# A change to a kernel

A Trainium2 kernel in raw Bass. Each change is traced through the code before it is run; then its result is given, and at the end why.

## The inputs

From the reference program:

~~~python
kernel_name = 'mk_decoder_postln_d1_seqx_r4_a7bde1'
~~~

The reference program's inputs, by name, type and shape:

~~~text
x: float32 [16, 100, 256]
ctx_1024: float32 [16, 361, 256]
L0_attn_Wq: float32 [256, 256]
L0_attn_bq: float32 [256]
L0_attn_Wk: float32 [256, 256]
L0_attn_bk: float32 [256]
L0_attn_Wv: float32 [256, 256]
L0_attn_bv: float32 [256]
L0_attn_Wo: float32 [256, 256]
L0_attn_bo: float32 [256]
L0_attn_Wd: float32 [64, 64]
L0_attn_bd: float32 [64]
L0_attn_Wg: float32 [64, 256]
L0_attn_bg: float32 [64]
L0_attn_Wgp: float32 [256, 64]
L0_attn_bgp: float32 [256]
L0_xattn_Wq: float32 [256, 256]
L0_xattn_bq: float32 [256]
L0_xattn_Wkv: float32 [256, 512]
L0_xattn_bkv: float32 [512]
L0_xattn_Wout: float32 [256, 256]
L0_xattn_bout: float32 [256]
L0_ffn_W_r: float32 [256, 256]
L0_ffn_W_k: float32 [256, 256]
L0_ffn_W_v: float32 [256, 256]
L0_ffn_mu_r: float32 [256]
L0_ffn_mu_k: float32 [256]
~~~

## The kernel

This version passes the check below. Parts that the changes do not touch are left out, as marked.

~~~python
import concourse.bass as bass
from concourse import mybir
from contextlib import ExitStack
F32 = mybir.dt.float32
F32R = mybir.dt.float32r
ACT = mybir.ActivationFunctionType
ALU = mybir.AluOpType
AX = mybir.AxisListType
B, S, D, SC = 16, 100, 256, 361
P = 128
C = D // P
SCP = SC + 1
H1, DH1 = 8, 32
HC1 = P // DH1
TOPK = max(int(S * 0.1), 1)
GATE = H1 * H1
H2, DH2 = 16, 16
NG = H2 // 2
KC = [(0, 128), (128, 128), (256, SC - 256)]
VW = 32
STACK = 3 * C
EPS = 1e-5
SCALE1 = float(DH1) ** -0.5
SCALE2 = float(DH2) ** -0.5
QSW = NG * 2 * S + 56
UNITS = 6
NPT = 3
SLOTS = 6
W_NAMES = ["q1", "k1", "v1", "o1", "q2", "k2", "v2", "o2", "r", "k", "v"]
VEC = {n: i for i, n in enumerate(
    ["bq1_0", "bq1_1", "bk1_0", "bk1_1", "bq2_0", "bq2_1", "bk2_0", "bk2_1",
     "mur_0", "mur_1", "muk_0", "muk_1", "bgp_0", "bgp_1", "bd", "bg"])}
NVEC = len(VEC)
ROWS = ["bv1", "bo1", "bv2", "bo2"]
def decoder_layer(nc, x, xT, ctxT, wpack, vecs, rows, wd, wg, wgp, consts, out):
    es = ExitStack()
    with es:
        def sb(name, shape, dt=F32):
            return es.enter_context(nc.sbuf_tensor(name, shape, dt))
        def sem(name):
            return es.enter_context(nc.semaphore(name))
        def two(make, name, *a):
            return [make(f"{name}{i}", *a) for i in range(2)]
        bank = [es.enter_context(nc.psum_tensor(f"bank{i}", [P, 512], F32)) for i in range(8)]
        w = sb("w", [P, len(W_NAMES), C, D])
        W = {n: w[:, i] for i, n in enumerate(W_NAMES)}
# ... lines 47 to 57 left out
        ROW = {n: rowb[:, i] for i, n in enumerate(ROWS)}
        mhalf = sb("mhalf", [P, 1])
        wkh, wkl, wvh, wvl = (sb(n, [P, C, D], F32R) for n in ("wkh", "wkl", "wvh", "wvl"))
        def v(name):
            return vec[:, VEC[name]:VEC[name] + 1]
# ... lines 63 to 83 left out
        p1 = two(sb, "p1", [S, H1, S])
        den1 = sb("den1", [S, H1])
        rden1 = two(sb, "rden1", [S, H1])
# ... lines 87 to 155 left out
        e1_ok, p1_ok, rden1_ok, pn_ok = (sem(n) for n in ("e1_ok", "p1_ok", "rden1_ok", "pn_ok"))
        pT_ps, pT_sb = sem("pT_ps"), sem("pT_sb")
        aT_ps, aT_sb = sem("aT_ps"), sem("aT_sb")
        d_ps, dmix_ok, mix_ok = sem("d_ps"), sem("dmix_ok"), sem("mix_ok")
        y1_ps, xbo_ok = sem("y1_ps"), sem("xbo_ok")
        ln1, ve1, rstd1 = sem("ln1"), sem("ve1"), sem("rstd1")
        x1T_ps, x1T_sb = sem("x1T_ps"), sem("x1T_sb")
# ... lines 163 to 189 left out
        N_W = 7
        def carry(eng):
            eng.sem_inc(carried, 1)
        block = es.enter_context(nc.Block())
        @block.sync
        def _(sp):
# ... lines 196 to 203 left out
            def load_x(b, par, reused):
                if reused:
                    sp.wait_ge(xbo_ok, b - 1)
                    carry(sp)
                sp.dma_start(xin[par][:], x[bass.ds(b, 1)].rearrange("a s d -> (a s) d")).then_inc(x_in[par], 16)
# ... lines 209 to 215 left out
            def stack_k(b, par, free):
                if free:
                    sp.wait_ge(pv_ok, 2 * UNITS * (b - 1))
                    carry(sp)
                for c in range(C):
                    sp.wait_ge(kl_ok, C * b + c + 1)
                    carry(sp)
                    for copy, src in enumerate((kh, kh, kl)):
                        sp.dma_start(ks[par][32 * copy:32 * copy + 32, 4 * c:4 * c + 4, :].bitcast(F32),
                                     src[:, c, :].bitcast(F32)).then_inc(ks_in[par], 16)
            def stack_q(b, par, free):
                if free:
                    sp.wait_ge(pv_ok, 2 * UNITS * (b - 1))
                    carry(sp)
                sp.wait_ge(ql_ok, b + 1)
                carry(sp)
                qv = qst[par][:, 0:NG * 2 * S].bitcast(F32).rearrange("p (c j q) -> p c j q", c=C, j=4)
                for c in range(C):
                    for copy, src in enumerate((qh, ql, qh)):
                        sp.dma_start(qv[32 * copy:32 * copy + 32, c],
                                     src[:, c].bitcast(F32).rearrange("p t q -> p (t q)")).then_inc(qs_in[par], 16)
            def max_row(b, par, half):
                sp.wait_ge(mrow_ok, 2 * b + half + 1)
                carry(sp)
                sp.dma_start(qst[par][96:97, half * 8 * S:(half + 1) * 8 * S].bitcast(F32)
                             .rearrange("p (h q) -> p h q", h=8), mrow[half][:].bitcast(F32)).then_inc(m_in[half], 16)
            def store(b, par):
                sp.wait_ge(ln3, 4 * (b + 1))
                carry(sp)
                sp.dma_start(out[bass.ds(b, 1)].rearrange("a s d -> (a s) d"), x3[par][:]).then_inc(out_done[par], 16)
            def load_ctx(b, par):
                sp.wait_ge(ctxl_ok, b - 1)
                carry(sp)
                sp.dma_start(ctxf[par][:], ctxT[bass.ds(b, 1)].rearrange("a p c s -> (a p) c s")
                             ).then_inc(ctx_in[par], 16)
            def window(b, par, prev2=True, nxt=True, nxt3=True):
                reused = not (isinstance(b, int) and b == 0)
                max_row(b, par, 0)
                if nxt:
                    stack_k(b + 1, 1 - par, reused)
                if prev2:
                    store(b - 2, par)
                if nxt:
                    stack_q(b + 1, 1 - par, reused)
                max_row(b, par, 1)
                if nxt3:
                    load_ctx(b + 3, 1 - par)
# ... lines 263 to 267 left out
            window(1, 1, prev2=False)
            with sp.Fori(0, (B - 6) // 2) as i:
                for k in range(2):
                    window(2 * i + 2 + k, k)
            window(B - 4, 0)
            window(B - 3, 1, nxt3=False)
            window(B - 2, 0, nxt3=False)
            window(B - 1, 1, nxt=False, nxt3=False)
            store(B - 2, 0)
            store(B - 1, 1)
# ... lines 278 to 280 left out
        def _(pool):
            pool.memset(ones_row[:], 1.0).then_inc(ones_ok, 1)
            pool.memset(mhalf[:], -0.5)
            def fetch_x(b, par, first):
                if first:
                    pool.wait_ge(xT_in, 16)
                else:
                    pool.wait_ge(v_ps, b - 1)
                pool.tensor_copy(xTb[par][:], xT_all[:, :, bass.ds(b * S, S)]).then_inc(xTb_ok, 1)
            def prepare_x(b, par, first):
                pool.wait_ge(x_in[par], 16 * (b // 2) + 16 if isinstance(b, int) else 8 * (b - par) + 16)
                if not first:
                    pool.wait_ge(ln1, 4 * (b - 2) + 1)
                pool.wait_ge(rows_ok, 2)
                pool.tensor_tensor(xbo[par][:], xin[par][:], ROW["bo1"][0:S], ALU.add).then_inc(xbo_ok, 1)
                if not first:
                    pool.wait_ge(mix_ok, b - 1)
                pool.wait_ge(gate_ok, C)
                pool.tensor_copy(gb[par][:], gate_all[:, :, bass.ds(b, 1)].rearrange("p c a -> p (c a)")
                                 ).then_inc(gb_ok, 1)
            def spread_keys(b, first):
                pool.wait_ge(qk_sb, 2 * C * (b + 1))
                if not first:
                    pool.wait_ge(s_ps, b)
                for c in range(C):
                    last = pool.tensor_tensor(kbd[:, c], kt[:, c:c + 1, :].broadcast_to([P, HC1, S]),
                                              quad_mask.rearrange("p (j a) -> p j a", a=1).broadcast_to([P, HC1, S]),
                                              ALU.mult)
                last.then_inc(kbd_ok, 1)
            def inv_std(n, ln, at, ve_s, rstd_s):
                pool.wait_ge(ln, at)
                carry(pool)
                pool.tensor_scalar(ve[:], mv[:, 1:2], EPS, None, ALU.add).then_inc(ve_s, 1)
                pool.wait_ge(ve_s, n + 1)
                pool.tensor_tensor(rstd[:], ve[:], mhalf[0:S], ALU.pow).then_inc(rstd_s, 1)
            def normalise(b, par):
                pool.wait_ge(rden1_ok, b + 1)
                pool.tensor_tensor(p1[par][:], p1[par][:],
                                   rden1[par][:].rearrange("p (h a) -> p h a", a=1).broadcast_to([S, H1, S]),
                                   ALU.mult).then_inc(pn_ok, 1)
            def s_window(b, par, prev=True, nxt=True):
                if nxt:
                    spread_keys(b + 1, False)
                if prev:
                    inv_std(b - 1, ln1, 4 * (b - 1) + 3, ve1, rstd1)
                normalise(b, par)
                if nxt:
                    prepare_x(b + 1, 1 - par, isinstance(b, int) and b == 0)
            fetch_x(0, 0, True)
            fetch_x(1, 1, True)
            prepare_x(0, 0, True)
            spread_keys(0, True)
            def s_full(b, par):
                s_window(b, par)
                fetch_x(b + 2, par, False)
            s_window(0, 0, prev=False)
            fetch_x(2, 0, False)
            with pool.Fori(0, (B - 4) // 2) as i:
                for k in range(2):
                    s_full(2 * i + 1 + k, (1 + k) % 2)
            s_full(B - 3, 1)
            s_window(B - 2, 0)
            s_window(B - 1, 1, nxt=False)
            inv_std(B - 1, ln1, 4 * (B - 1) + 3, ve1, rstd1)
            def ctx_low(b, par, first):
                pool.wait_ge(ctxh_ok, b + 1)
                pool.tensor_tensor(ctxl[:], ctxf[par][:], ctxh[:].bitcast(F32), ALU.subtract).then_inc(ctxl_ok, 1)
            def q_split(b, first):
                pool.wait_ge(qf_ok, b + 1)
                if not first:
                    pool.wait_ge(ql_ok, b)
                    pool.wait_ge(qh_ok, b)
                for c in range(C):
                    last = pool.tensor_tensor(qm[:, c], qf[:, c:c + 1, :].broadcast_to([P, 2, S]),
                                              pair_mask.rearrange("p (t a) -> p t a", a=1).broadcast_to([P, 2, S]),
                                              ALU.mult)
                last.then_inc(qm_ok, 1)
                pool.wait_ge(qm_ok, b + 1)
                pool.wait_ge(qh_ok, b + 1)
                pool.tensor_tensor(ql[:], qm[:], qh[:].bitcast(F32), ALU.subtract).then_inc(ql_ok, 1)
            def residual2(b, first):
                if not first:
                    pool.wait_ge(ln2, 4 * (b - 1) + 1)
                pool.tensor_tensor(xres[:], x1_all[:, bass.ds(b * D, D)], ROW["bo2"][0:S], ALU.add
                                   ).then_inc(xres_ok, 1)
            def x_window(b, par, prev=True, prev2=True, nxt=True, nxt2=True):
                if prev2:
                    n = b - 2
                    pool.wait_ge(x2T_ok, n + 1)
                    pool.wait_ge(xrk_ok, n) if not (isinstance(b, int) and b == 2) else None
                    pool.tensor_tensor(dx[:], x2T[:, :, 1:1 + S], x2T[:, :, 0:S], ALU.subtract).then_inc(dx_ok, 1)
                    pool.wait_ge(kr_ok, n + 1)
                    pool.tensor_tensor(ka[:], kr[:], kr[:], ALU.mult).then_inc(ka_ok, 1)
                    inv_std(n, ln3, 4 * n + 3, ve3, rstd3)
                if nxt:
                    q_split(b + 1, False)
                if prev:
                    residual2(b - 1, isinstance(b, int) and b == 1)
                    inv_std(b - 1, ln2, 4 * (b - 1) + 3, ve2, rstd2)
                if nxt2:
                    ctx_low(b + 2, par, False)
            def x_tail(n):
                pool.wait_ge(x2T_ok, n + 1)
                pool.wait_ge(xrk_ok, n)
                pool.tensor_tensor(dx[:], x2T[:, :, 1:1 + S], x2T[:, :, 0:S], ALU.subtract).then_inc(dx_ok, 1)
                pool.wait_ge(kr_ok, n + 1)
                pool.tensor_tensor(ka[:], kr[:], kr[:], ALU.mult).then_inc(ka_ok, 1)
                inv_std(n, ln3, 4 * n + 3, ve3, rstd3)
            pool.wait_ge(ln1, 4 * B)
            ctx_low(0, 0, True)
            q_split(0, True)
# ... lines 392 to 406 left out
        def _(act):
# ... lines 408 to 417 left out
            for c in range(C):
                act.activation(gate_all[:, c], bank[3][:, c * B:(c + 1) * B], ACT.Identity, bias=v(f"bgp_{c}")
                               ).then_inc(gate_ok, 1)
            def evac_qk(b, first):
                act.wait_ge(qk_ps, b + 1)
                if not first:
                    act.wait_ge(s_ps, b)
                    act.wait_ge(kbd_ok, b)
                for n, (dst, name) in enumerate(((qs, "bq1"), (kt, "bk1"))):
                    for c in range(C):
                        k = (n * C + c) * S
                        act.activation(dst[:, c], b_qk[:, k:k + S], ACT.Identity, bias=v(f"{name}_{c}")
                                       ).then_inc(qk_sb, 1)
            def evac_scores(b, par, first):
                for c in range(C):
                    act.wait_ge(s_ps, b + 1)
                    if not first:
                        act.wait_ge(p1_ok, b - 1)
                    act.activation(s_sb[par][:, HC1 * c:HC1 * c + HC1].rearrange("p h k -> p (h k)"),
                                   b_s[c][0:S, 0:HC1 * S], ACT.Copy).then_inc(s_ok, 1)
            def exps1(b, par, heads, first):
                act.wait_ge(negm_ok, b + 1)
                if not first:
                    act.wait_ge(p1_ok, b)
                for h in heads:
                    act.activation(e1[:, h], s_sb[par][:, h], ACT.Exp, bias=negm1[:, h:h + 1], scale=SCALE1
                                   ).then_inc(e1_ok, 1)
            def evac_pT(b, k, first):
                act.wait_ge(pT_ps, 2 * b + k + 1)
                if not first:
                    act.wait_ge(aT_ps, b)
                act.activation(pT1[:, HC1 * k:HC1 * k + HC1].rearrange("p h k -> p (h k)"),
                               b_pT[0:S, 0:HC1 * S], ACT.Copy).then_inc(pT_sb, 1)
            def evac_aT(b, first):
                act.wait_ge(aT_ps, b + 1)
                if not first:
                    act.wait_ge(mix_ok, b)
                act.activation(aT[:].rearrange("p c q -> p (c q)"), b_aT[:, 0:C * S], ACT.Copy).then_inc(aT_sb, 1)
            def evac_x1T(b):
                act.wait_ge(x1T_ps, b + 1)
                act.activation(x1T_all[:, :, bass.ds(b * S, S)], b_aT[:, 0:C * S].rearrange("p (c q) -> p c q", c=C),
                               ACT.Copy).then_inc(x1T_sb, 1)
            def s_window(b, par, prev=True, prev_first=False, nxt=True, first=False):
                if prev:
                    evac_pT(b - 1, 0, prev_first)
                    evac_pT(b - 1, 1, prev_first)
                exps1(b, par, range(H1), first)
                if nxt:
                    evac_qk(b + 1, False)
                if prev:
                    evac_aT(b - 1, prev_first)
                if nxt:
                    evac_scores(b + 1, 1 - par, isinstance(b, int) and b == 0)
                if prev:
                    evac_x1T(b - 1)
            evac_qk(0, True)
            evac_scores(0, 0, True)
            s_window(0, 0, prev=False, first=True)
            s_window(1, 1, prev_first=True)
            with act.Fori(0, (B - 4) // 2) as i:
                for k in range(2):
                    s_window(2 * i + 2 + k, k)
            s_window(B - 2, 0)
            s_window(B - 1, 1, nxt=False)
            evac_pT(B - 1, 0, False)
            evac_pT(B - 1, 1, False)
            evac_aT(B - 1, False)
            evac_x1T(B - 1)
            def k_high(b, par_prev, c, first):
                act.wait_ge(k_ps, C * b + c + 1)
                if not first and c == 0:
                    act.wait_ge(ks_in[par_prev], 16 * STACK * stacked(b - 1))
                act.activation(kh[:, c], b_m[c][:, 0:SCP], ACT.Identity, bias=v(f"bk2_{c}")).then_inc(kh_ok, 1)
            def stacked(b):
                return b // 2 + 1 if isinstance(b, int) else b // 2 + 1
            def q_full(b, first):
                act.wait_ge(q_ps, b + 1)
                if not first:
                    act.wait_ge(qm_ok, b)
                for c in range(C):
                    last = act.activation(qf[:, c], b_m[1][:, c * S:(c + 1) * S], ACT.Identity, bias=v(f"bq2_{c}"))
                last.then_inc(qf_ok, 1)
            def exp2(b, u, no_slot_wait=False):
                n = 2 * UNITS * b + u
                rows_n = KC[u % 3][1]
                act.wait_ge(t_ps, n + 1)
                if not no_slot_wait:
                    act.wait_ge(pv_ok, n - SLOTS + 1)
                act.activation(pe2[0:rows_n, u % SLOTS],
                               b_t[u % NPT][0:rows_n].rearrange("p (g q) -> p g q", g=2)[:, :, 0:2 * S],
                               ACT.Exp, scale=SCALE2).then_inc(exp_ok, 1)
            def neg_max(b, half, first):
                act.wait_ge(mT_ps, 2 * b + half + 1)
                if not first:
                    act.wait_ge(m_in[half], 16 * b)
                act.activation(mrow[half][:], b_m[0][0:8, 0:S], ACT.Copy, scale=-1.0).then_inc(mrow_ok, 1)
            def out_T(b, first):
                act.wait_ge(pv_ok, 2 * UNITS * (b + 1))
                if not first:
                    act.wait_ge(ot_ps, b)
                act.activation(oT[:].rearrange("p h q -> p (h q)"), b_o[:, 0:4 * S], ACT.Copy).then_inc(oT_ok, 1)
            def att_T(b, first):
                act.wait_ge(at_ps, b + 1)
                if not first:
                    act.wait_ge(y2_ps, b)
                act.activation(attT[:].rearrange("p c q -> p (c q)"), b_m[0][:, 0:C * S], ACT.Copy).then_inc(attT_ok, 1)
            def ffn_T(n, first):
                act.wait_ge(x2T_ps, n + 1)
                if first:
                    act.wait_ge(zeroed, 1)
                else:
                    act.wait_ge(xrk_ok, n)
                act.activation(x2T[:, :, 1:1 + S], b_m[0][:, 0:C * S].rearrange("p (c q) -> p c q", c=C),
                               ACT.Copy).then_inc(x2T_ok, 1)
            def ffn_rk(n, first):
                act.wait_ge(r_ps, n + 1)
                if not first:
                    act.wait_ge(sg_ok, n)
                act.activation(th[:], b_m[1][0:S, 0:D], ACT.Tanh, scale=0.5).then_inc(th_ok, 1)
                act.wait_ge(kf_ps, n + 1)
                if not first:
                    act.wait_ge(ka_ok, n)
                act.activation(kr[:].rearrange("p c q -> p (c q)"), b_m[0][:, 0:C * S], ACT.Relu).then_inc(kr_ok, 1)
            def x_window(b, par, prev=True, prev2=True, nxt=True):
                small = isinstance(b, int)
                if nxt:
# ... lines 544 to 574 left out
            x_window(3, 1)
            with act.Fori(0, (B - 6) // 2) as i:
                for k in range(2):
                    x_window(2 * i + 4 + k, k)
# ... lines 579 to 589 left out
        def _(pe):
# ... lines 591 to 605 left out
            pe.wait_ge(gate_ok, C)
            def project(b, par, first):
                if not first:
                    pe.wait_ge(qk_sb, 2 * C * b)
                pe.wait_ge(xTb_ok, b + 1)
                for n, name in enumerate(("q1", "k1")):
                    for c in range(C):
                        o = b_qk[:, (n * C + c) * S:(n * C + c + 1) * S]
                        for i in range(C):
                            last = pe.matmul(o, W[name][:, i, c * P:(c + 1) * P], xTb[par][:, i],
                                             start=(i == 0), stop=(i == C - 1))
                last.then_inc(qk_ps, 1)
                if not first:
                    pe.wait_ge(v_sb, b)
                for i in range(C):
                    last = pe.matmul(b_v[0:S, 0:D], xTb[par][:, i], W["v1"][:, i], start=(i == 0), stop=(i == C - 1))
                last.then_inc(v_ps, 1)
            def scores(b, par, first):
                pe.wait_ge(qk_sb, 2 * C * (b + 1))
                pe.wait_ge(kbd_ok, b + 1)
                if not first:
                    pe.wait_ge(s_ok, 2 * b)
                for c in range(C):
                    last = pe.matmul(b_s[c][0:S, 0:HC1 * S], qs[:, c], kbd[:, c].rearrange("p h k -> p (h k)"),
                                     start=True, stop=True)
                last.then_inc(s_ps, 1)
            def turn_probs(b, par, k, first):
                pe.wait_ge(pn_ok, b + 1)
                if not first:
                    pe.wait_ge(pT_sb, 2 * b + k)
                for h in range(HC1 * k, HC1 * k + HC1):
                    last = pe.transpose(b_pT[0:S, (h % HC1) * S:(h % HC1 + 1) * S], p1[par][:, h], ident[0:S, 0:S])
                last.then_inc(pT_ps, 1)
            def mix_values(b, par, first):
                pe.wait_ge(pT_sb, 2 * b + 2)
                pe.wait_ge(v_sb, b + 1)
                if not first:
                    pe.wait_ge(x1T_sb, b)
                for h in range(H1):
                    j, c = h % HC1, h // HC1
                    last = pe.matmul(b_aT[DH1 * j:DH1 * (j + 1), c * S:(c + 1) * S],
                                     v1[par][:, DH1 * h:DH1 * (h + 1)], pT1[:, h], start=True, stop=True)
                last.then_inc(aT_ps, 1)
            def distil(b, first):
                pe.wait_ge(aT_sb, b + 1)
                if not first:
                    pe.wait_ge(dmix_ok, b)
                pe.matmul(b_d[:, 0:C * S], wd_sb[:], aT[:].rearrange("p c q -> p (c q)"), start=True, stop=True
                          ).then_inc(d_ps, 1)
            def out1(b, first):
                pe.wait_ge(mix_ok, b + 1)
                if not first:
                    pe.wait_ge(ln1, 4 * (b - 1) + 1)
                for c in range(C):
                    last = pe.matmul(b_y[0:S, 0:D], mixT[:, c], W["o1"][:, c], start=(c == 0), stop=(c == C - 1))
                last.then_inc(y1_ps, 1)
            def turn_x1(b):
                pe.wait_ge(ln1, 4 * (b + 1))
                for c in range(C):
                    last = pe.transpose(b_aT[:, c * S:(c + 1) * S], x1b[:, c * P:(c + 1) * P], ident[0:S, 0:S])
                last.then_inc(x1T_ps, 1)
            def s_window(b, par, prev=True, prev_first=False, nxt=True):
                q = 1 - par
                if prev:
                    turn_probs(b - 1, q, 0, prev_first)
                if nxt:
                    project(b + 1, q, False)
                if prev:
                    turn_probs(b - 1, q, 1, False)
                    mix_values(b - 1, q, prev_first)
                if nxt:
                    scores(b + 1, q, False)
                if prev:
                    distil(b - 1, prev_first)
                    out1(b - 1, prev_first)
                    turn_x1(b - 1)
            project(0, 0, True)
            scores(0, 0, True)
            s_window(0, 0, prev=False)
            s_window(1, 1, prev_first=True)
            with pe.Fori(0, (B - 4) // 2) as i:
                for k in range(2):
                    s_window(2 * i + 2 + k, k)
            s_window(B - 2, 0)
            s_window(B - 1, 1, nxt=False)
            turn_probs(B - 1, 1, 0, False)
            turn_probs(B - 1, 1, 1, False)
            mix_values(B - 1, 1, False)
            distil(B - 1, False)
            out1(B - 1, False)
            turn_x1(B - 1)
            def split_product(o, pairs):
                todo = [(a, m) for wh, wl, xh, xl in pairs for a, m in ((wh, xh), (wh, xl), (wl, xh))]
                for n, (a, m) in enumerate(todo):
                    last = pe.matmul(o, a, m, start=(n == 0), stop=(n == len(todo) - 1))
                return last
            def proj_k(b, c, wait):
                if c == 0:
                    pe.wait_ge(ctxl_ok, b + 1)
                for s_, n_ in wait:
                    pe.wait_ge(s_, n_)
                co = slice(c * P, (c + 1) * P)
                split_product(b_m[c][:, 0:SCP], [(wkh[:, i, co], wkl[:, i, co], ctxh[:, i], ctxl[:, i])
                                                 for i in range(C)]).then_inc(k_ps, 1)
            def proj_v(b, part, wait):
                for s_, n_ in wait:
                    pe.wait_ge(s_, n_)
                for kc in ((0, 1), (2,))[part]:
                    k0, n = KC[kc]
                    o = b_m[part][0:n, (kc % 2) * D:(kc % 2 + 1) * D]
                    last = split_product(o, [(ctxh[:, i, k0:k0 + n], ctxl[:, i, k0:k0 + n], wvh[:, i], wvl[:, i])
                                             for i in range(C)])
                last.then_inc(v2_ps, 1)
            def head_max(b, par, h, first=False):
                n = H2 * b + h
                if h == 0:
                    pe.wait_ge(ks_in[par], 16 * STACK * (b // 2 + 1))
                    pe.wait_ge(qs_in[par], 16 * STACK * (b // 2 + 1))
                if not (first and h < 2):
                    pe.wait_ge(max_ok, n - 1)
                pe.matmul(b_max[h % 2][0:S, 0:SCP], qst[par][0:96, h * S:(h + 1) * S], ks[par][0:96, h // 2, :],
                          start=True, stop=True).then_inc(max_ps, 1)
            def turn_max(b, par, half, wait):
                pe.wait_ge(max_ok, H2 * b + 8 * half + 8)
                for s_, n_ in wait:
                    pe.wait_ge(s_, n_)
                pe.transpose(b_m[0][0:8, 0:S], m2[par][:, 8 * half:8 * half + 8], ident[0:S, 0:S]).then_inc(mT_ps, 1)
            def t_unit(b, par, u, first=False):
                n = 2 * UNITS * b + u
                gp, (k0, kn) = u // 3, KC[u % 3]
                if u % UNITS == 0:
                    pe.wait_ge(m_in[u // UNITS], 16 * (b + 1))
                if not (first and u < NPT):
                    pe.wait_ge(exp_ok, n - NPT + 1)
                for i in range(2):
                    g = 2 * gp + i
                    last = pe.matmul(b_t[u % NPT][0:kn, i * D:(i + 1) * D], ks[par][:, g, k0:k0 + kn],
                                     qst[par][:, g * 2 * S:g * 2 * S + D], start=True, stop=True)
                last.then_inc(t_ps, 1)
# ... lines 745 to 758 left out
            def proj_q(b, wait):
                for s_, n_ in wait:
                    pe.wait_ge(s_, n_)
                for c in range(C):
                    for i in range(C):
                        last = pe.matmul(b_m[1][:, c * S:(c + 1) * S], W["q2"][:, i, c * P:(c + 1) * P],
                                         x1T_all[:, i, bass.ds(b * S, S)], start=(i == 0), stop=(i == C - 1))
                last.then_inc(q_ps, 1)
            def turn_out(b, wait):
                pe.wait_ge(oT_ok, b + 1)
                for s_, n_ in wait:
                    pe.wait_ge(s_, n_)
                for k in range(4):
                    last = pe.transpose(b_m[0][0:S, k * P:(k + 1) * P], oT[:, k], ident)
                last.then_inc(ot_ps, 1)
            def turn_att(b):
                pe.wait_ge(att_ok, b + 1)
                av = att[:].rearrange("p h d -> p (h d)")
                for c in range(C):
                    last = pe.transpose(b_m[0][:, c * S:(c + 1) * S], av[:, c * P:(c + 1) * P], ident[0:S, 0:S])
                last.then_inc(at_ps, 1)
            def out2(b, wait):
                pe.wait_ge(attT_ok, b + 1)
                for s_, n_ in wait:
                    pe.wait_ge(s_, n_)
                for c in range(C):
                    last = pe.matmul(b_m[1][0:S, 0:D], attT[:, c], W["o2"][:, c], start=(c == 0), stop=(c == C - 1))
                last.then_inc(y2_ps, 1)
            def turn_x2(n, wait):
                pe.wait_ge(ln2, 4 * (n + 1))
                for s_, n_ in wait:
                    pe.wait_ge(s_, n_)
                for c in range(C):
                    last = pe.transpose(b_m[0][:, c * S:(c + 1) * S], x2[:, c * P:(c + 1) * P], ident[0:S, 0:S])
                last.then_inc(x2T_ps, 1)
            def ffn_in(n, wait):
                pe.wait_ge(xrk_ok, n + 1)
                for s_, n_ in wait:
                    pe.wait_ge(s_, n_)
                for i in range(C):
                    last = pe.matmul(b_m[1][0:S, 0:D], xr[:, i], W["r"][:, i], start=(i == 0), stop=(i == C - 1))
                last.then_inc(r_ps, 1)
                for c in range(C):
                    for i in range(C):
                        last = pe.matmul(b_m[0][:, c * S:(c + 1) * S], W["k"][:, i, c * P:(c + 1) * P], xk[:, i],
                                         start=(i == 0), stop=(i == C - 1))
                last.then_inc(kf_ps, 1)
            def ffn_out(n):
                pe.wait_ge(ka_ok, n + 1)
                pe.wait_ge(th_ok, n + 1)
                for i in range(C):
                    last = pe.matmul(b_m[1][0:S, 0:D], ka[:, i], W["v"][:, i], start=(i == 0), stop=(i == C - 1))
                last.then_inc(f_ps, 1)
            def x_window(b, par, prev=True, prev2=True, nxt=True):
                first = isinstance(b, int) and b == 0
                pfirst = isinstance(b, int) and b == 1
# ... lines 815 to 883 left out
                turn_max(b, par, 1, [(attT_ok, b)] if prev else [(mrow_ok, 2 * b + 1)])
            pe.wait_ge(x1T_sb, B)
            pe.wait_ge(wsplit, 4)
            pe.wait_ge(zeroed, 2)
            pe.wait_ge(ln1, 4 * B)
            proj_k(0, 0, [])
            proj_k(0, 1, [])
# ... lines 891 to 918 left out
        def _(dve):
# ... lines 920 to 932 left out
            dve.wait_ge(gate_t, 1)
            dve.tensor_scalar(g1s[:], g1[:], 0.5, 0.5, ALU.mult, ALU.add).then_inc(gate_u, 1)
            dve.wait_ge(rows_ok, 2)
            dve.wait_ge(zeroed, 2)
            def values(b, par):
                dve.wait_ge(v_ps, b + 1)
                if not (isinstance(b, int) and b < 2):
                    dve.wait_ge(aT_ps, b - 1)
                dve.tensor_tensor(v1[par][:], b_v[0:S, 0:D], ROW["bv1"][0:S], ALU.add).then_inc(v_sb, 1)
            def distilled(b, par):
                dve.wait_ge(d_ps, b + 1)
                dve.scalar_tensor_tensor(dmix[:].rearrange("p c q -> p (c q)"), b_d[:, 0:C * S], v("bd"),
                                         aT[:].rearrange("p c q -> p (c q)"), ALU.add, ALU.subtract
                                         ).then_inc(dmix_ok, 1)
                dve.wait_ge(dmix_ok, b + 1)
                dve.wait_ge(gb_ok, b + 1)
                if not (isinstance(b, int) and b == 0):
                    dve.wait_ge(y1_ps, b)
                for c in range(C):
                    last = dve.scalar_tensor_tensor(mixT[:, c], dmix[:, c], gb[par][:, c:c + 1], aT[:, c],
                                                    ALU.mult, ALU.add)
                last.then_inc(mix_ok, 1)
            def stats(n, ln, y):
                dve.wait_ge(ln, 4 * n + 1)
                dve.bn_stats(st[:], y[:]).then_inc(ln, 1)
                dve.wait_ge(ln, 4 * n + 2)
                carry(dve)
                dve.bn_aggr(mv[:], st[:]).then_inc(ln, 1)
            def norm(n, ln, rstd_s, y, dst):
                dve.wait_ge(ln, 4 * n + 3)
                dve.wait_ge(rstd_s, n + 1)
                return dve.tensor_scalar(dst, y[:], mv[:, 0:1], rstd[:], ALU.subtract, ALU.mult)
            def residual1(b, par):
                dve.wait_ge(y1_ps, b + 1)
                dve.wait_ge(xbo_ok, b + 1)
                dve.tensor_tensor(y1[:], b_y[0:S, 0:D], xbo[par][:], ALU.add).then_inc(ln1, 1)
                stats(b, ln1, y1)
            def norm1(b):
                if not (isinstance(b, int) and b == 0):
                    dve.wait_ge(x1T_ps, b)
                norm(b, ln1, rstd1, y1, x1b[:])
                norm(b, ln1, rstd1, y1, x1_all[:, bass.ds(b * D, D)]).then_inc(ln1, 1)
            def s_window(b, par, prev=True, nxt=True):
                first = isinstance(b, int) and b == 0
                q = 1 - par
                dve.wait_ge(s_ok, 2 * b + 2)
                carry(dve)
                for h in range(H1):
                    last = dve.max(top1[:, h], s_sb[par][:, h])
                last.then_inc(top1_ok, 1)
                dve.wait_ge(top1_ok, b + 1)
                if not first:
                    dve.wait_ge(e1_ok, H1 * b)
                dve.tensor_scalar(negm1[:], top1[:, :, 0], -SCALE1, None, ALU.mult).then_inc(negm_ok, 1)
                for h in range(H1):
                    last = dve.match_replace(rest[:, h], top1[:, h], s_sb[par][:, h], -3.0e38)
                last.then_inc(rest_ok, 1)
                dve.wait_ge(rest_ok, b + 1)
                carry(dve)
                for h in range(H1):
                    last = dve.max(top2[:, h], rest[:, h])
                last.then_inc(top2_ok, 1)
                if prev:
                    distilled(b - 1, q)
                if nxt:
                    values(b + 1, q)
                dve.wait_ge(top2_ok, b + 1)
                dve.wait_ge(e1_ok, H1 * (b + 1))
                if not (isinstance(b, int) and b < 2):
                    dve.wait_ge(pT_ps, 2 * (b - 1))
                for h in range(H1):
                    last = dve.scalar_tensor_tensor(p1[par][:, h], s_sb[par][:, h],
                                                    top2[:, h, TOPK - 9:TOPK - 8], e1[:, h],
                                                    ALU.is_ge, ALU.mult, accum_out=den1[:, h:h + 1])
                    if prev and h == 3:
                        residual1(b - 1, q)
                last.then_inc(p1_ok, 1)
                dve.wait_ge(p1_ok, b + 1)
                dve.reciprocal(rden1[par][:], den1[:]).then_inc(rden1_ok, 1)
                if prev:
                    norm1(b - 1)
            values(0, 0)
            s_window(0, 0, prev=False)
            s_window(1, 1)
            with dve.Fori(0, (B - 4) // 2) as i:
                for k in range(2):
                    s_window(2 * i + 2 + k, k)
            s_window(B - 2, 0)
            dve.wait_ge(w_in, 16 * N_W)
            for hi, src in ((wkh, W["k2"]), (wvh, W["v2"])):
                dve.tensor_copy(hi[:], src).then_inc(wsplit, 1)
            dve.wait_ge(wsplit, 2)
            for hi, lo, src in ((wkh, wkl, W["k2"]), (wvh, wvl, W["v2"])):
                dve.tensor_tensor(lo[:], src, hi[:].bitcast(F32), ALU.subtract).then_inc(wsplit, 1)
            s_window(B - 1, 1, nxt=False)
            distilled(B - 1, 1)
            residual1(B - 1, 1)
            norm1(B - 1)
            def ctx_high(b, par, reuse):
                dve.wait_ge(ctx_in[par], 16 * (b // 2 + 1))
                if reuse:
                    dve.wait_ge(v2_ps, 2 * b)
                dve.tensor_copy(ctxh[:], ctxf[par][:]).then_inc(ctxh_ok, 1)
            def k_low(b, c):
                dve.wait_ge(kh_ok, C * b + c + 1)
                dve.scalar_tensor_tensor(kl[:, c], b_m[c][:, 0:SCP], v(f"bk2_{c}"), kh[:, c].bitcast(F32),
                                         ALU.add, ALU.subtract).then_inc(kl_ok, 1)
            def values2(b, par, part, reuse):
                dve.wait_ge(v2_ps, 2 * b + part + 1)
                if reuse:
                    dve.wait_ge(pv_ok, 2 * UNITS * (b - 1))
                for kc in ((0, 1), (2,))[part]:
                    n = KC[kc][1]
                    dve.tensor_tensor(vx[par][0:n, kc, :, 0:DH2],
                                      b_m[part][0:n, (kc % 2) * D:(kc % 2 + 1) * D].rearrange("p (h d) -> p h d", d=DH2),
                                      ROW["bv2"][0:n].rearrange("p (h d) -> p h d", d=DH2), ALU.add
                                      ).then_inc(v2_sb, 1)
            def q_high(b, par_prev, first):
                dve.wait_ge(qm_ok, b + 1)
                if not first:
                    dve.wait_ge(qs_in[par_prev], 16 * STACK * ((b - 1) // 2 + 1))
                dve.tensor_copy(qh[:], qm[:]).then_inc(qh_ok, 1)
            def head_max(b, par, h, first):
                n = H2 * b + h
                dve.wait_ge(max_ps, n + 1)
                if h == 0 and not first:
                    dve.wait_ge(mT_ps, 2 * (b - 1))
                dve.tensor_reduce(m2[par][:, h:h + 1], b_max[h % 2][0:S, 0:SC], AX.X, ALU.max).then_inc(max_ok, 1)
            def attention(b):
                dve.wait_ge(ot_ps, b + 1)
                ov = b_m[0][0:S, :].rearrange("p (h e) -> p h e", e=VW)
                dve.reciprocal(rden2[:], ov[:, :, DH2]).then_inc(rden2_ok, 1)
                dve.wait_ge(rden2_ok, b + 1)
                if not (isinstance(b, int) and b == 0):
                    dve.wait_ge(at_ps, b)
                dve.tensor_tensor(att[:], ov[:, :, 0:DH2],
                                  rden2[:].rearrange("p (h a) -> p h a", a=1).broadcast_to([S, H2, DH2]),
                                  ALU.mult).then_inc(att_ok, 1)
            def residual2(b):
                dve.wait_ge(y2_ps, b + 1)
                dve.wait_ge(xres_ok, b + 1)
                dve.tensor_tensor(y2[:], b_m[1][0:S, 0:D], xres[:], ALU.add).then_inc(ln2, 1)
                stats(b, ln2, y2)
            def norm2(b):
                if not (isinstance(b, int) and b == 0):
                    dve.wait_ge(x2T_ps, b)
                norm(b, ln2, rstd2, y2, x2[:]).then_inc(ln2, 1)
            def shift_mix(n):
                dve.wait_ge(dx_ok, n + 1)
                if not (isinstance(n, int) and n == 0):
                    dve.wait_ge(kf_ps, n)
                for c in range(C):
                    dve.scalar_tensor_tensor(xr[:, c], dx[:, c], v(f"mur_{c}"), x2T[:, c, 0:S], ALU.mult, ALU.add)
                    last = dve.scalar_tensor_tensor(xk[:, c], dx[:, c], v(f"muk_{c}"), x2T[:, c, 0:S],
                                                    ALU.mult, ALU.add)
                last.then_inc(xrk_ok, 1)
            def sigmoid_r(n):
                dve.wait_ge(th_ok, n + 1)
                dve.tensor_scalar(sg[:], th[:], 0.5, 0.5, ALU.mult, ALU.add).then_inc(sg_ok, 1)
            def residual3(n):
                dve.wait_ge(f_ps, n + 1)
                dve.wait_ge(sg_ok, n + 1)
                dve.tensor_tensor(rv[:], b_m[1][0:S, 0:D], sg[:], ALU.mult).then_inc(rv_ok, 1)
                dve.wait_ge(rv_ok, n + 1)
                dve.tensor_tensor(y3[:], rv[:], x2[:], ALU.add).then_inc(ln3, 1)
                stats(n, ln3, y3)
            def norm3(n, par):
                if not (isinstance(n, int) and n < 2):
                    dve.wait_ge(out_done[par], 16 * (n // 2))
                norm(n, ln3, rstd3, y3, x3[par][:]).then_inc(ln3, 1)
            def x_window(b, par, prev=True, prev2=True, nxt=True, nxt2=True):
                small = isinstance(b, int)
                fm = small and b < 2
# ... lines 1106 to 1174 left out
def kernel(**inputs):
# ... lines 1176 to 1179 left out
    def chunks(m):
        return m.reshape(C, P, -1).transpose(1, 0, 2)
# ... lines 1182 to 1209 left out
    args = [nc.dram_tensor(k, m.shape, mybir.dt.from_np(m.dtype), kind="ExternalInput").ap()
            for k, m in arrays.items()]
    out = nc.dram_tensor("out_0", (B, S, D), F32, kind="ExternalOutput").ap()
# ... lines 1213 to 1216 left out
~~~

## The check

Each version is built for the chip and then run in the instruction-level simulator with its race detector on. The run must end, and the outputs must be finite and agree with the reference within bounds. A version can fail by a data race, a semaphore race, a deadlock, NaN or inf, wrong values, a read of memory that it has not written, or a refusal by the build. The simulator fills memory that was never written with NaN and refuses most reads of bytes that still belong to an earlier tile.

## Change 1, to the kernel above

~~~diff
--- before.py
+++ after.py
@@ -315,32 +315,37 @@
                 pool.tensor_tensor(rstd[:], ve[:], mhalf[0:S], ALU.pow).then_inc(rstd_s, 1)
             def normalise(b, par):
                 pool.wait_ge(rden1_ok, b + 1)
-                pool.tensor_tensor(p1[par][:], p1[par][:],
-                                   rden1[par][:].rearrange("p (h a) -> p h a", a=1).broadcast_to([S, H1, S]),
-                                   ALU.mult).then_inc(pn_ok, 1)
-            def s_window(b, par, prev=True, nxt=True):
-                if nxt:
-                    spread_keys(b + 1, False)
-                if prev:
-                    inv_std(b - 1, ln1, 4 * (b - 1) + 3, ve1, rstd1)
-                normalise(b, par)
-                if nxt:
-                    prepare_x(b + 1, 1 - par, isinstance(b, int) and b == 0)
+                for k in range(2):
+                    hs = slice(HC1 * k, HC1 * (k + 1))
+                    pool.tensor_tensor(p1[par][:, hs], p1[par][:, hs],
+                                       rden1[par][:, hs].rearrange("p (h a) -> p h a", a=1).broadcast_to([S, HC1, S]),
+                                       ALU.mult).then_inc(pn_ok, 1)
+            def s_window(b, par, prev=True, prev2=True, nxt2=True, nxt3=True):
+                if prev:
+                    normalise(b - 1, 1 - par)
+                if prev2:
+                    inv_std(b - 2, ln1, 4 * (b - 2) + 3, ve1, rstd1)
+                prepare_x(b, par, isinstance(b, int) and b < 2)
+                if nxt2:
+                    spread_keys(b + 2, False)
+                if nxt3:
+                    fetch_x(b + 3, 1 - par, False)
             fetch_x(0, 0, True)
             fetch_x(1, 1, True)
-            prepare_x(0, 0, True)
             spread_keys(0, True)
-            def s_full(b, par):
-                s_window(b, par)
-                fetch_x(b + 2, par, False)
-            s_window(0, 0, prev=False)
             fetch_x(2, 0, False)
-            with pool.Fori(0, (B - 4) // 2) as i:
+            spread_keys(1, False)
+            s_window(0, 0, prev=False, prev2=False)
+            s_window(1, 1, prev2=False)
+            with pool.Fori(0, (B - 6) // 2) as i:
                 for k in range(2):
-                    s_full(2 * i + 1 + k, (1 + k) % 2)
-            s_full(B - 3, 1)
-            s_window(B - 2, 0)
-            s_window(B - 1, 1, nxt=False)
+                    s_window(2 * i + 2 + k, k)
+            s_window(B - 4, 0)
+            s_window(B - 3, 1, nxt3=False)
+            s_window(B - 2, 0, nxt2=False, nxt3=False)
+            s_window(B - 1, 1, nxt2=False, nxt3=False)
+            normalise(B - 1, 1)
+            inv_std(B - 2, ln1, 4 * (B - 2) + 3, ve1, rstd1)
             inv_std(B - 1, ln1, 4 * (B - 1) + 3, ve1, rstd1)
             def ctx_low(b, par, first):
                 pool.wait_ge(ctxh_ok, b + 1)
@@ -457,31 +462,36 @@
                 act.wait_ge(x1T_ps, b + 1)
                 act.activation(x1T_all[:, :, bass.ds(b * S, S)], b_aT[:, 0:C * S].rearrange("p (c q) -> p c q", c=C),
                                ACT.Copy).then_inc(x1T_sb, 1)
-            def s_window(b, par, prev=True, prev_first=False, nxt=True, first=False):
+            def s_window(b, par, prev=True, prev2=True, nxt=True, nxt2=True):
+                first, prev_first = (isinstance(b, int) and b == n for n in range(2))
+                if nxt:
+                    evac_scores(b + 1, 1 - par, first)
                 if prev:
                     evac_pT(b - 1, 0, prev_first)
+                exps1(b, par, range(0, HC1), first)
+                if prev:
                     evac_pT(b - 1, 1, prev_first)
-                exps1(b, par, range(H1), first)
-                if nxt:
-                    evac_qk(b + 1, False)
+                exps1(b, par, range(HC1, H1), first)
                 if prev:
                     evac_aT(b - 1, prev_first)
-                if nxt:
-                    evac_scores(b + 1, 1 - par, isinstance(b, int) and b == 0)
-                if prev:
-                    evac_x1T(b - 1)
+                if nxt2:
+                    evac_qk(b + 2, False)
+                if prev2:
+                    evac_x1T(b - 2)
             evac_qk(0, True)
             evac_scores(0, 0, True)
-            s_window(0, 0, prev=False, first=True)
-            s_window(1, 1, prev_first=True)
+            evac_qk(1, False)
+            s_window(0, 0, prev=False, prev2=False)
+            s_window(1, 1, prev2=False)
             with act.Fori(0, (B - 4) // 2) as i:
                 for k in range(2):
                     s_window(2 * i + 2 + k, k)
-            s_window(B - 2, 0)
-            s_window(B - 1, 1, nxt=False)
+            s_window(B - 2, 0, nxt2=False)
+            s_window(B - 1, 1, nxt=False, nxt2=False)
             evac_pT(B - 1, 0, False)
             evac_pT(B - 1, 1, False)
             evac_aT(B - 1, False)
+            evac_x1T(B - 2)
             evac_x1T(B - 1)
             def k_high(b, par_prev, c, first):
                 act.wait_ge(k_ps, C * b + c + 1)
@@ -620,7 +630,7 @@
                 for i in range(C):
                     last = pe.matmul(b_v[0:S, 0:D], xTb[par][:, i], W["v1"][:, i], start=(i == 0), stop=(i == C - 1))
                 last.then_inc(v_ps, 1)
-            def scores(b, par, first):
+            def scores(b, first):
                 pe.wait_ge(qk_sb, 2 * C * (b + 1))
                 pe.wait_ge(kbd_ok, b + 1)
                 if not first:
@@ -630,17 +640,17 @@
                                      start=True, stop=True)
                 last.then_inc(s_ps, 1)
             def turn_probs(b, par, k, first):
-                pe.wait_ge(pn_ok, b + 1)
+                pe.wait_ge(pn_ok, 2 * b + k + 1)
                 if not first:
                     pe.wait_ge(pT_sb, 2 * b + k)
                 for h in range(HC1 * k, HC1 * k + HC1):
                     last = pe.transpose(b_pT[0:S, (h % HC1) * S:(h % HC1 + 1) * S], p1[par][:, h], ident[0:S, 0:S])
                 last.then_inc(pT_ps, 1)
-            def mix_values(b, par, first):
+            def mix_values(b, par):
                 pe.wait_ge(pT_sb, 2 * b + 2)
                 pe.wait_ge(v_sb, b + 1)
-                if not first:
-                    pe.wait_ge(x1T_sb, b)
+                if not (isinstance(b, int) and b < 2):
+                    pe.wait_ge(x1T_sb, b - 1)
                 for h in range(H1):
                     j, c = h % HC1, h // HC1
                     last = pe.matmul(b_aT[DH1 * j:DH1 * (j + 1), c * S:(c + 1) * S],
@@ -659,41 +669,46 @@
                 for c in range(C):
                     last = pe.matmul(b_y[0:S, 0:D], mixT[:, c], W["o1"][:, c], start=(c == 0), stop=(c == C - 1))
                 last.then_inc(y1_ps, 1)
-            def turn_x1(b):
+            def turn_x1(b, at):
                 pe.wait_ge(ln1, 4 * (b + 1))
+                pe.wait_ge(aT_sb, at)
                 for c in range(C):
                     last = pe.transpose(b_aT[:, c * S:(c + 1) * S], x1b[:, c * P:(c + 1) * P], ident[0:S, 0:S])
                 last.then_inc(x1T_ps, 1)
-            def s_window(b, par, prev=True, prev_first=False, nxt=True):
+            def s_window(b, par, prev=True, prev2=True, nxt=True, nxt2=True):
                 q = 1 - par
+                prev_first = isinstance(b, int) and b == 1
+                if nxt:
+                    scores(b + 1, False)
                 if prev:
                     turn_probs(b - 1, q, 0, prev_first)
-                if nxt:
-                    project(b + 1, q, False)
-                if prev:
                     turn_probs(b - 1, q, 1, False)
-                    mix_values(b - 1, q, prev_first)
-                if nxt:
-                    scores(b + 1, q, False)
-                if prev:
+                    mix_values(b - 1, q)
                     distil(b - 1, prev_first)
+                if nxt2:
+                    project(b + 2, par, False)
+                if prev:
                     out1(b - 1, prev_first)
-                    turn_x1(b - 1)
+                if prev2:
+                    turn_x1(b - 2, b)
             project(0, 0, True)
-            scores(0, 0, True)
-            s_window(0, 0, prev=False)
-            s_window(1, 1, prev_first=True)
+            scores(0, True)
+            project(1, 1, False)
+            s_window(0, 0, prev=False, prev2=False)
+            s_window(1, 1, prev2=False)
             with pe.Fori(0, (B - 4) // 2) as i:
                 for k in range(2):
                     s_window(2 * i + 2 + k, k)
-            s_window(B - 2, 0)
-            s_window(B - 1, 1, nxt=False)
+            s_window(B - 2, 0, nxt2=False)
+            s_window(B - 1, 1, nxt=False, nxt2=False)
             turn_probs(B - 1, 1, 0, False)
             turn_probs(B - 1, 1, 1, False)
-            mix_values(B - 1, 1, False)
+            mix_values(B - 1, 1)
             distil(B - 1, False)
             out1(B - 1, False)
-            turn_x1(B - 1)
+            turn_x1(B - 2, B)
+            pe.wait_ge(x1T_sb, B - 1)
+            turn_x1(B - 1, B)
             def split_product(o, pairs):
                 todo = [(a, m) for wh, wl, xh, xl in pairs for a, m in ((wh, xh), (wh, xl), (wl, xh))]
                 for n, (a, m) in enumerate(todo):
@@ -972,7 +987,7 @@
                     dve.wait_ge(x1T_ps, b)
                 norm(b, ln1, rstd1, y1, x1b[:])
                 norm(b, ln1, rstd1, y1, x1_all[:, bass.ds(b * D, D)]).then_inc(ln1, 1)
-            def s_window(b, par, prev=True, nxt=True):
+            def s_window(b, par, prev=True, prev2=True, nxt=True):
                 first = isinstance(b, int) and b == 0
                 q = 1 - par
                 dve.wait_ge(s_ok, 2 * b + 2)
@@ -992,6 +1007,8 @@
                 for h in range(H1):
                     last = dve.max(top2[:, h], rest[:, h])
                 last.then_inc(top2_ok, 1)
+                if prev2:
+                    norm1(b - 2)
                 if prev:
                     distilled(b - 1, q)
                 if nxt:
@@ -1004,16 +1021,14 @@
                     last = dve.scalar_tensor_tensor(p1[par][:, h], s_sb[par][:, h],
                                                     top2[:, h, TOPK - 9:TOPK - 8], e1[:, h],
                                                     ALU.is_ge, ALU.mult, accum_out=den1[:, h:h + 1])
-                    if prev and h == 3:
-                        residual1(b - 1, q)
                 last.then_inc(p1_ok, 1)
                 dve.wait_ge(p1_ok, b + 1)
                 dve.reciprocal(rden1[par][:], den1[:]).then_inc(rden1_ok, 1)
                 if prev:
-                    norm1(b - 1)
+                    residual1(b - 1, q)
             values(0, 0)
-            s_window(0, 0, prev=False)
-            s_window(1, 1)
+            s_window(0, 0, prev=False, prev2=False)
+            s_window(1, 1, prev2=False)
             with dve.Fori(0, (B - 4) // 2) as i:
                 for k in range(2):
                     s_window(2 * i + 2 + k, k)
@@ -1025,6 +1040,7 @@
             for hi, lo, src in ((wkh, wkl, W["k2"]), (wvh, wvl, W["v2"])):
                 dve.tensor_tensor(lo[:], src, hi[:].bitcast(F32), ALU.subtract).then_inc(wsplit, 1)
             s_window(B - 1, 1, nxt=False)
+            norm1(B - 2)
             distilled(B - 1, 1)
             residual1(B - 1, 1)
             norm1(B - 1)
~~~

### Trace

1. Hunks in order.
- Pool: `normalise` becomes two instructions over 4 heads each (`p1`, `rden1`, `pn_ok` +2). `s_window` now does normalise(b-1), inv_std(b-2), prepare_x(b), spread_keys(b+2), fetch_x(b+3). Prologue, loop and tail are reshaped.
- ACT: the order is evac_scores(b+1), evac_pT(b-1) interleaved with two halves of exps1(b), evac_aT(b-1), evac_qk(b+2), evac_x1T(b-2).
- PE: `scores` loses `par`. `turn_probs` waits `pn_ok` 2b+k+1. `mix_values` waits `x1T_sb` b-1. `turn_x1` gains a wait on `aT_sb`. project moves to b+2 and turn_x1 to b-2.
- DVE: norm1(b-2) follows `top2`. residual1(b-1) moves to the end of the window. norm1(B-2) is added before the tail.

2. Pool trip counts, B = 16. Windows are 0, 1, loop 2..11 (5 trips of 2), 12, 13, 14, 15. fetch_x covers 0, 1, 2 and then 3..15 from windows 0..12. spread_keys covers 0, 1 and then 2..15 from windows 0..13. prepare_x covers 0..15. normalise covers 0..14 in windows 1..15, and 15 in the tail. inv_std covers 0..13 in windows 2..15, then 14 and 15. Each index occurs once and in order.

3. The other engines. ACT, PE and DVE run 0, 1, loop 2..13, 14, 15. Scores and evac_scores 1..15 come from windows 0..14. project and evac_qk 2..15 come from windows 0..13. evac_x1T and turn_x1 0..13 come from windows 2..15, with 14 and 15 in the tails. norm1 matches. Nothing is missed or doubled.

4. Does `pn_ok` count correctly? normalise(n) raises it to 2n+1 and 2n+2, and turn_probs(n,k) waits 2n+k+1, so heads 4k..4k+3 are finished when read. `rden1[par][:, hs]` is [100,4], broadcast to [100,4,100], matching `p1[par][:, hs]`. DVE rewrites `p1[par]` and `rden1[par]` at b after `pT_ps` ≥ 2(b-1), which is turn_probs(b-2,1), itself behind `pn_ok` 2(b-2)+2. Both halves are covered.

5. `b_aT` now carries mix(b-1), then turn_x1(b-2), then mix(b). May turn_x1 overwrite unread mix output? `pe.wait_ge(aT_sb, at)` with at=b means evac_aT(b-1) is complete. May mix(b) overwrite unread x1T? It waits `x1T_sb` ≥ b-1, so evac_x1T(0..b-2) are complete. For mix(1), no turn_x1 came before (the loop wait is ≥ 0, true at once), and mix(0) was evacuated because distil(0) waited `aT_sb` 1 earlier on PE. In the tail, mix(15) waits 14; turn_x1(14,16) waits `aT_sb` 16; then `x1T_sb` 15 precedes turn_x1(15). All uses of the bank are ordered.

6. Single-buffered `y1`, `mv`, `rstd` and `ve` across the shifted norm. The DVE order is residual1(0) in window 1 (`ln1` 1..3), norm1(0) in window 2 (4), residual1(1) in window 2 (5..7), and so on. In the tail norm1(14) gives 60, residual1(15) 61..63, norm1(15) 64. residual1(n+1) always follows norm1(n), which waited `rstd1` n+1, so Pool has read `mv` by then. inv_std(n) waits 4n+3, which follows norm1(n-1), so `rstd` is free. The back-to-back inv_std(14), inv_std(15) are separated by `ln1` 63, which needs norm1(14) and hence `rstd1` 15.

7. `x1b` is rewritten by norm1(n) after `x1T_ps` ≥ n, meaning turn_x1(n-1) is done. For n=0 in the loop this wait is 0, and `x1b` has no earlier reader. In window b it needs turn_x1(b-3), last on PE in window b-1.

8. Is `qs`/`kt`/`kbd`/`b_qk` free for the two-ahead projection? project(b+2) waits `qk_sb` 4(b+2), so evac_qk(b+1) is done. evac_qk(b+2) waits `s_ps` b+2 and `kbd_ok` b+2, so scores(b+1) and spread_keys(b+1) are done. spread_keys(b+2) waits `s_ps` b+2. `b_v` is guarded by `v_sb` b+2, and `v1[q]` by `aT_ps` b, i.e. mix(b-1), the last user of that parity. fetch_x(b+3) waits `v_ps` b+2, so project(b+1) has released that `xTb` half.

9. `s_sb`, `e1`, `xbo` and `gb`. evac_scores(b+1) waits `p1_ok` b, so window b-1 has read that parity; evac_scores(1) skips it with `s_sb[1]` fresh. Both exps1 halves wait `p1_ok` b before writing `e1`. prepare_x(b) with b ≥ 2 waits `ln1` 4(b-2)+1 and `mix_ok` b-1, the last readers two windows back. b=0 and b=1 write fresh halves.

10. Start-up cycle? PE project(0); ACT evac_qk(0) gives `qk_sb` 4; Pool spread_keys(0) gives `kbd_ok` 1; scores(0) gives `s_ps` 1; ACT evacuates scores(0). project(1) needs `xTb_ok` 2 and `v_sb` 1, both available. ACT evac_qk(1) gives 8, and Pool spread_keys(1) (after `v_ps` 1) gives `kbd_ok` 2. scores(1) starts window 0. project(2) needs `v_sb` 2 from DVE values(1), whose `v_ps` 2 is already set, and `xTb_ok` 3 from fetch_x(2).

11. Steady-state cycle in window b? scores(b+1) needs only window b-1 work. Pool normalise(b-1) needs `rden1_ok` b, also from window b-1. turn_probs(b-1,0) → evac_pT; first exps need `negm_ok`, early on DVE; evac_pT 1, mix(b-1), evac_aT, distil(b-1), distilled(b-1). DVE norm1(b-2) needs Pool inv_std(b-2), fed by residual1(b-2) of the previous window. values(b+1) then frees project(b+2); out1(b-1) needs `mix_ok` b; residual1(b-1) follows with `xbo_ok` b from Pool window b-1. turn_x1(b-2) needs norm1(b-2), already issued. evac_qk(b+2) and evac_x1T(b-2) close on those. No edge points backwards.

12. Tail cycle? Pool normalise(15) waits `rden1_ok` 16, produced before DVE norm1(14). inv_std(14) follows, then DVE norm1(14), distilled(15), residual1(15), inv_std(15). PE out1(15) does not sit behind turn_x1(14). ACT evac_x1T(14) precedes evac_x1T(15), as PE requires. It drains.

13. Waits moved with prepare_x(0): `x_in`, `rows_ok` 2 and `gate_ok` C used to precede spread_keys(0). Does the mask read or scores(0) lose cover? spread_keys(0) waits `qk_sb` 4, and ACT issues those after its `gate_ok` activations; PE waits `gate_ok` before project. So `gate_ok` remains implied. `rows_ok` is produced in lines left out; neither ACT nor DVE shows a rows evacuation after its gate work, and the lines before it are unseen. This cannot be settled fully.

14. Same-engine hazards on DVE: removing residual1 from the middle of the `p1` loop leaves eight instructions writing separate heads, and `p1_ok` b+1 still precedes the reciprocal of `den1`. The Trainium skill's vector engine page says the DRAIN does not make a same-engine read after write safe, and that a semaphore does; norm1's `mv` and `rstd` reads have `ln1` and `rstd1` waits, and `y1` was finished before `ln1` 4n+1 was met in stats. Every increment on these semaphores still comes from one engine.

15. Weighing. All shifted counts, trip ranges and buffer lifetimes agree. The riskiest access is turn_x1(b-2) into `b_aT` between two mix_values, closed by `pe.wait_ge(aT_sb, at)` and `pe.wait_ge(x1T_sb, b - 1)`. The residual doubt is a start-up dependency in omitted lines. The forecast is a pass.

Verdict before the run: it passes the check (chance of passing: 88 in 100).

### Result

The version passed the check.

## Why change 1 passed

A near version failed with a data race:

~~~text
PsumBankConflict: PSUM bank conflict (core 0): PE WRITE(bank5) and the earlier Activation READ(bank5) both use PSUM bank 5, partitions 0-31, and nothing orders them: the earlier instruction is Activation instruction #293 and engine PE is only synchronized with Activation instructions through #292.
Prior Instruction I-1170 : ACT Activation wait:S[x1T_ps]>=15 out=[dt.float32@xT_all_set+1400:[[3200, 128], [1600, 2], [1, 100]]] in=[dt.float32@bank5_set:[[512, 128], [1, 200]], 0, 1, 0] func=ActivationFunctionType.Copy  update:S[x1T_sb]++1
[cut]
~~~

From that version to this one:

~~~diff
--- before.py
+++ after.py
@@ -708,4 +708,5 @@
             out1(B - 1, False)
             turn_x1(B - 2, B)
+            pe.wait_ge(x1T_sb, B - 1)
             turn_x1(B - 1, B)
             def split_product(o, pairs):
~~~

The easiest place to break is the drain on PE. `turn_x1(B - 2, B)` and `turn_x1(B - 1, B)` both write `b_aT`, and ACT's `evac_x1T(B - 2)` must read it between them.

Inside the windows this is covered by `mix_values`. It stands between two `turn_x1` calls and waits `pe.wait_ge(x1T_sb, b - 1)`. In the tail `mix_values(B - 1, 1)` comes before both calls, and it waits only for 14, so it covers items 0 to 13.

The waits inside `turn_x1(B - 1, B)` do not help. `aT_sb` 16 covers `evac_aT(15)`, which ACT issues before `evac_x1T(14)`. `ln1` 64 needs `norm1(15)`, which waits `x1T_ps` 15. That shows the transpose was written, not that it was read. The line `pe.wait_ge(x1T_sb, B - 1)` waits for 15, the increment of `evac_x1T(14)`.

The near version lacks only that line. Its message names an ACT read of bank5 with `wait:S[x1T_ps]>=15` and output offset 1400 = 14 * 100, which fits `evac_x1T(14)`. The PE writer is not named, but `turn_x1(15)` is PE's first write to that bank after the transpose that `evac_x1T(14)` reads, and the added line stands directly before it. #292 is likely `evac_aT(15)`, the ACT evacuation issued just before. The rule comes from the message; the Trainium skill's PSUM page also requires two engines on one bank and quadrant to be kept apart.

On a chip. No chip run of this version is shown, and a pass in the simulator leaves that open.

The trace in hindsight. The forecast was right. Step 5 decided it: it followed `b_aT` into the tail and noted that "`x1T_sb` 15 precedes turn_x1(15)". Step 15 names the access between two `mix_values` as the riskiest, while the near version's failure is in the tail, which step 5 had covered.

Step 9 is false in "the last readers two windows back". `residual1(b-2)` and `distilled(b-2)` run in DVE window b-1, one window back; the wait values themselves are right.

Step 13 rested on left-out lines about `rows_ok`. The pass settles that doubt for the simulator only. The message also shows the evacuation writing `xT_all_set`, an overlap with the input that no step checked. `fetch_x(n)` finishes before `project(n)` and so before `evac_x1T(n)`.

To carry over. When a software pipeline is deepened and a PSUM bank is shared by two kinds of product, recheck the drain: a wait carried by the product in between is missing where two writes of the same kind follow each other. A semaphore showing that the first was written does not show that it was read.
